# A change to a kernel

A Trainium2 kernel in raw Bass. Each change is traced through the code before it is run; then its result is given, and at the end why.

## The inputs

From the reference program:

~~~python
kernel_name = 'mk_prb_d2_jaxref_r4_2d0a06'
~~~

The reference program's inputs, by name, type and shape:

~~~text
L0_attn_seq_embeddings: float32 [8, 1024, 256]
L0_attn_in_proj_w: float32 [1024, 256]
L0_attn_conv_w: float32 [512, 1, 4]
L0_attn_conv_b: float32 [512]
L0_attn_x_proj_w: float32 [96, 512]
L0_attn_dt_proj_w: float32 [512, 64]
L0_attn_dt_proj_b: float32 [512]
L0_attn_A_log: float32 [512, 16]
L0_attn_D: float32 [512]
L0_attn_out_proj_w: float32 [256, 512]
L0_attn_ffn_w1: float32 [1024, 256]
L0_attn_ffn_b1: float32 [1024]
L0_attn_ffn_w2: float32 [256, 1024]
L0_attn_ffn_b2: float32 [256]
L0_ffn_scores: float32 [1024, 8]
L0_ffn_expert_weights: float32 [1024, 2]
L0_ffn_top_experts: int32 [1024, 2]
L0_ffn_w1: float32 [256, 2048]
L0_ffn_w2: float32 [2048, 256]
L1_attn_qkv_w: float32 [256, 768]
L1_attn_qkv_b: float32 [768]
L1_attn_w1_write: float32 [256, 64]
L1_attn_w2_write: float32 [256, 64]
L1_attn_w1_read: float32 [256, 64]
L1_attn_w2_read: float32 [256, 64]
L1_attn_memv_w: float32 [256, 256]
L1_attn_memv_b: float32 [256]
L1_attn_memg_w: float32 [256, 16]
L1_attn_memg_b: float32 [16]
L1_attn_mem_scale: float32 [16]
L1_attn_out_w: float32 [256, 256]
L1_attn_out_b: float32 [256]
L1_attn_J: float32 [6, 6]
L1_attn_decays: float32 [16]
L1_ffn_W1: float32 [1024, 256]
L1_ffn_b1: float32 [1024]
L1_ffn_W2: float32 [256, 1024]
L1_ffn_b2: float32 [256]
L1_ffn_scale: float32 []
~~~

## The kernel

This version passes the check below. Parts that the changes do not touch are left out, as marked.

~~~python
from contextlib import ExitStack
import concourse.bass as bass
from concourse import mybir
F32 = mybir.dt.float32
F32R = mybir.dt.float32r
BF16 = mybir.dt.bfloat16
ALU = mybir.AluOpType
ACT = mybir.ActivationFunctionType
AX_X = mybir.AxisListType.X
P = 128
B, S, D = 8, 1024, 256
NT = S // P
KD = D // P
HALF = 512
NC = S // HALF
TC = HALF // P
DI, NS, DTR, NCONV = 512, 16, 64, 4
# ... lines 18 to 21 left out
H, DH, NG = 16, 16, 8
VC = 2 * (DH + 1)
VW = 64
SLOTS = 4
VP = 32
NPQ = 21
FCH = 3
FR = 7 * H
# ... lines 30 to 37 left out
def columns(layout):
    at, out = 0, {}
# ... lines 40 to 47 left out
    plan, owner, count = {}, {}, {"a": 0, "v": 0}
    for n, (name, banks, drainers) in enumerate(units):
        need = {"a": 0, "v": 0}
        for bank in banks:
            for who, k in owner.get(bank, {}).items():
                need[who] = max(need[who], k)
        for who in drainers:
            count[who] += 1
        for bank in banks:
            owner[bank] = {who: count[who] for who in drainers}
        assert name not in plan
        plan[name] = (banks, n + 1, need, dict(owner[banks[0]]))
# ... lines 60 to 81 left out
MD = MI // ND
STEPS = ND * NS * MD
# ... lines 84 to 133 left out
def side_times():
    at, out = 0.0, []
    for i in range(NH + 2):
        at = max(at, float(i * STEPS))
        for unit in side_units(i):
            long = PASSES[unit[0]] / PER_STEP
            edge = (int(at) // (NS * MD) + 1) * NS * MD
            if long > 1 and at + long > edge + 0.5:
                at = edge + 1.0
# ... lines 143 to 145 left out
def put(table, at, task, end=NH * STEPS):
# ... lines 147 to 210 left out
def layer1_names():
    out = [(("1",) + u, "a") for u in LN_UNITS]
    for t in range(NT):
        out += [(("pa", t), "av"), (("pb", t), "av")]
    out += [(("lt", c), "a") for c in range(NC)]
    out += [(("jw", c), "a") for c in range(NC)]
    for ch in range(FCH):
# ... lines 218 to 224 stand in the diff
    return [(jt, ch) for ch in range(NC) for jt in range(TC * (ch + 1))]
def max_width(it, ch):
    return min(HALF, (it + 1) * P - ch * HALF)
def exp_width(jt, ch):
    return min(HALF, (ch + 1) * HALF - jt * P)
def attention_events():
    sm = [("sm", g, it, ch) for g in range(NG) for it, ch in max_chunks()]
    st = [("st", g, jt, ch) for g in range(NG) for jt, ch in exp_chunks()]
    per_max, per_exp = len(max_chunks()), len(exp_chunks())
    ev, turn = [], []
    def maxima(i):
        if i < len(sm):
            ev.append(sm[i])
        if 0 < i - ROWS_LAG < len(sm) and (i - ROWS_LAG + 1) % per_max == 0:
# ... lines 239 to 244 stand in the diff
        if 0 <= u - PV_LAG < len(st) and (u - PV_LAG) % 2:
            _, g, jt, ch = st[u - PV_LAG]
            ev.append(("pv", g, jt, ch))
            if jt == TC * (ch + 1) - 1:
                turn.append((u + 1, ("turn", g, ch)))
                if ch == NC - 1:
                    turn.append((u + 1 + TURN_LAG, ("ot", g)))
# ... lines 252 to 254 left out
    return ev
def exps_plan():
    plan, at = [], 0
    for _, _, jt, ch in EXPS:
        width = 2 * exp_width(jt, ch)
        if at + width > RING_COLS:
            at = 0
        need = max([n // 2 + 1 for n, (a, w, _) in enumerate(plan) if a < at + width and at < a + w], default=0)
# ... lines 263 to 269 stand in the diff
EVENTS = attention_events()
EXPS = [e for e in EVENTS if e[0] == "st"]
RING_COLS = 4 * S
EXPS_AT = exps_plan()
LAST_MAX = ("sm", NG - 1, NT - 1, NC - 1)
WIDE = [[4, 5], [6, 7], [0, 1]]
# ... lines 276 to 282 stand in the diff
    out = [(("zt", k, c), "a") for c in range(NC) for k in range(KD)]
    out += [(("e1", k, c), "v") for k in range(KD) for c in range(NC)]
    out += [(("e2", q), "v") for q in range(MF // 2)]
    for c in range(NC):
        out += [(("g", c, m), "a") for m in range(MF)]
    return out
L0_PLAN = ring_plan(layer0_units())
ROW_PLAN = ring_plan(narrow(layer1_names()) + wide_units() + narrow(tail_names()))
def build(nc, x_in, w_in, p_in, moe1_in, moe2_in, resid, out):
    ctx = ExitStack()
    with ctx:
        def sb(name, shape, dt=F32, where=ctx):
            return where.enter_context(nc.sbuf_tensor(name, shape, dt))
        def sem(name):
            return ctx.enter_context(nc.semaphore(name))
# ... lines 298 to 301 left out
        def place(at, *buffers):
            views = []
            for name, shape, *dt in buffers:
                views.append(nc.alloc_sbuf_tensor_at(name, shape, dt[0] if dt else F32, offset=at))
                n = 4
                for extent in shape[1:]:
                    n *= extent
                at += -(-n // 32) * 32
            assert at <= arena_end, (at, arena_end)
            return views + [at]
        def param(name):
            a, b = P_AT[name]
            return p_all[:, a:b]
        ident = param("ident")
# ... lines 316 to 330 left out
        xm1, delta1, du1, h0, _ = place(
            par1_at, ("xm1", [P, MI, HALF]), ("delta1", [P, MI, HALF]), ("du1", [P, MI, HALF]), ("h0", [P, MF, HALF]))
        yT, _ = place(raw_at, ("yT", [P, MI, HALF]))
        moe2, moe_h, _ = place(par1_at, ("moe2", [P, ME, D]), ("moe_h", [P, 3, HALF]))
        moe1, _ = place(par1_at + 3 * MI * HALF * 4, ("moe1", [P, KD, ME * P]))
        xm, delta, du, gate = (xm0, xm1), (delta0, delta1), (du0, du1), (gate0, gate1)
        w_up0 = w_mlp0[:, 0:KD * FF].rearrange("p (k n) -> p k n", k=KD)
        w_down0 = w_mlp0[:, KD * FF:].rearrange("p (k n) -> p k n", k=MF)
# ... lines 339 to 359 stand in the diff
        parts = [parts0, parts1]
        pt1, pt2, outer, _ = place(
            body_at, ("pt1", [P, NT, 2 * 4 * H]), ("pt2", [P, NT, 2 * 4 * H]), ("outer", [P, 2, 2 * H, 4, 4]))
        lines, norm, linesT, jlines, _ = place(
            parts1_at, ("lines", [P, NT, 2 * H, 6]), ("norm", [P, NT * 2 * H]), ("linesT", [6 * H, S]),
            ("jlines", [P, NT, H, 6]))
        feat_w, feat_r, gsum, prod, gate_in, mem_in, gate8, _ = place(
            features_at, ("feat_w", [P, NT, NPQ * H]), ("feat_r", [P, NT, NPQ * H]), ("gsum", [FR, 2, S + 1]),
            ("prod", [P, FCH, S]), ("gate_in", [P, NT, H]), ("mem_in", [P, NT, H]), ("gate8", [P, NT]))
        exps, oT, _ = place(features_at, ("exps", [P, RING_COLS]), ("oT", [P, S]))
# ... lines 370 to 428 left out
        setup1_a = sem("setup1_a")
# ... lines 430 to 436 left out
        ring_filled = sem("ring_filled")
        drained_a = sem("drained_a")
# ... lines 439 to 451 left out
        lines_sqrt = sem("lines_sqrt")
        lines_done = sem("lines_done")
        feat_w_done = sem("feat_w_done")
        feat_r_done = sem("feat_r_done")
        sig_done = sem("sig_done")
        gates_read = sem("gates_read")
        maxed = sem("maxed")
# ... lines 459 to 464 stand in the diff
        setup1_p = sem("setup1_p")
        q_in = [sem(f"q_in{g}") for g in range(NG)]
        k_in = [sem(f"k_in{g}") for g in range(NG)]
        neg_in = [sem(f"neg_in{g}") for g in range(NG)]
# ... lines 469 to 475 stand in the diff
                nc.tensor.wait_ge(drained_a, need["a"])
            if need["v"]:
                nc.tensor.wait_ge(drained_v, need["v"])
            return ps[:, banks[0]:banks[-1] + 1, :].rearrange("p b n -> p (b n)")
        def full(eng, plan, unit):
            banks, ready, _, _ = plan[unit]
            eng.wait_ge(ring_filled, ready)
            return ps[:, banks[0]:banks[-1] + 1, :].rearrange("p b n -> p (b n)")
        def drained(eng, plan, unit, who):
            eng.wait_ge(drained_a if who == "a" else drained_v, plan[unit][3][who])
        chain = {"v": 0, "a": 0, "p": 0}
        def link(who, ins):
            chain[who] += 1
            signal = {"v": chain_v, "a": chain_a, "p": chain_p}[who]
            ins.then_inc(signal, 1)
            {"v": nc.vector, "a": nc.scalar, "p": nc.gpsimd}[who].wait_ge(signal, chain[who])
# ... lines 492 to 506 left out
        def products(eng, dst, c6):
            by_q = dst[:, :, :].rearrange("p t (q h) -> p t q h", h=H)
            at = 0
# ... lines 510 to 516 left out
        block = ctx.enter_context(nc.Block())
        @block.sync
        def _(sp):
# ... lines 520 to 569 left out
            for b in range(B):
# ... lines 571 to 579 left out
                if b + 1 < B:
                    sp.wait_ge(rows_in, 160)
                    drained(sp, ROW_PLAN, ("1", "xt", NC - 1, KD - 1), "a")
# ... lines 583 to 586 left out
                def stack(g):
                    group = g // 4
                    q_hi, q_lo, k_hi, k_lo = parts[group]
                    for i in range(2):
                        for who in "av":
                            drained(sp, ROW_PLAN, ("qk", group, i, 1), who)
                    if g >= SLOTS:
                        full(sp, ROW_PLAN, last_exp(g - SLOTS))
                    if g >= SLOTS or b:
                        for row in (48, 112):
                            sp.dma_start(qs[row:row + 2, g % SLOTS, :].bitcast(F32), zero_rows.bitcast(F32))\
                              .then_inc(q_in[g], 16)
                    for half in range(2):
                        for hi, lo, dst, signal, order in ((q_hi, q_lo, qs, q_in, "hhl"),
                                                           (k_hi, k_lo, ks, k_in, "hlh")):
                            j = 2 * (g % 4) + half
                            for r, part in enumerate(order):
                                src = hi if part == "h" else lo
                                row = 64 * half + DH * r
                                sp.dma_start(dst[row:row + DH, g % SLOTS, :].bitcast(F32),
                                             src[DH * j:DH * (j + 1), :].bitcast(F32)).then_inc(signal[g], 16)
                def maxima_rows(g):
# ... lines 609 to 616 stand in the diff
                stack(2)
                stack(3)
                maxima_rows(1)
                for g in range(2, NG):
                    maxima_rows(g)
                    if g + 2 < NG:
                        stack(g + 2)
                for i in range(NT // 2):
                    sp.wait_ge(out_sum, i + 1)
                    sp.dma_start(out[b, 2 * i * P:(2 * i + 2) * P, :].rearrange("(t p) d -> p t d", p=P),
                                 done[:, i, :, :]).then_inc(out_left, 16)
                sp.wait_ge(out_left, 16 * (NT // 2))
                end_round(sp, b + 2, leader=True)
        @block.tensor
        def _(pe):
            mm, tp = nc.tensor.matmul, nc.tensor.transpose
            def mlp_down(plan, unit, tag_hidden, down, first, last_one):
                drained(pe, plan, unit, "a")
# ... lines 635 to 638 left out
            def side(unit):
# ... lines 640 to 647 left out
                elif kind == "xm":
                    m = unit[2]
                    drained(pe, L0_PLAN, ("xt", j // NC, j % NC, KD - 1), "a")
# ... lines 651 to 654 left out
                elif kind == "cv":
                    m = unit[2]
                    drained(pe, L0_PLAN, ("xm", j, m), "a")
# ... lines 658 to 660 left out
                elif kind == "res":
                    t = unit[2]
                    w = weight("in", KD)
                    at = (j % NC) * HALF + t * P
# ... lines 665 to 716 left out
            for i in range(NC * ME + 1):
                if i < NC * ME:
# ... lines 719 to 726 left out
                    last.then_inc(ring_filled, 1)
# ... lines 728 to 734 left out
            def add_y(j, e, u, d):
                slot = piece_of(j, e, u, d) % W_SLOTS
                for t in range(TC):
                    last = mm(acc_tile(t)[:, d * P:(d + 1) * P], heavy[:, slot, t * P:(t + 1) * P], ident,
                              is_transpose=True, start=(u == 0 and d == 0 and t % 2 == 0), stop=(u == NS),
                              skip_group_check=True)
# ... lines 741 to 756 left out
            def attention(b):
# ... lines 758 to 761 left out
                for e in EVENTS:
                    kind, g = e[0], e[1]
                    if kind == "sm":
                        it, ch = e[2], e[3]
                        both = claim(plan, e)
                        if it == 0:
                            pe.wait_ge(q_in[g], 96 if g < SLOTS and b == 0 else 128)
                            pe.wait_ge(k_in[g], 96)
                        n, diagonal = max_width(it, ch), it // TC == ch
                        for i in range(2):
                            head = slice(i * 64, i * 64 + 64)
                            last = mm(both[:, i * HALF:i * HALF + n], qs[head, g % SLOTS, it * P:(it + 1) * P],
# ... lines 774 to 809 stand in the diff
                            jt = e[2] - 1 + parity
                            at, n = EXPS_AT[u][0], exp_width(jt, ch)
                            into = slice((ch + 1) * HALF - n, (ch + 1) * HALF)
                            for i in range(2):
                                tile = VP * (2 * parity + i)
                                last = mm(pv_acc[tile:tile + VP, into], vals[:, jt, 2 * g + i, :],
                                          exps[:, at + i * n:at + (i + 1) * n], start=jt < 2,
                                          stop=jt >= TC * (ch + 1) - 2, skip_group_check=True)
                            u += 1
                        last.then_inc(pt_read, 1)
                    elif kind == "ot":
# ... lines 821 to 829 stand in the diff
                for unit in LN_UNITS:
                    _, c, k = unit
                    bank = claim(plan, ("1",) + unit)
                    if b == 0:
                        pe.wait_ge(xn_done, TC * (c + 1))
                    for tt in range(TC):
                        last = tp(bank[:, tt * P:(tt + 1) * P], xn1[:, TC * c + tt, k * P:(k + 1) * P], ident)
                    last.then_inc(ring_filled, 1)
                ta, tb = weight("ta", KD), weight("tb", KD)
                for t in range(NT):
                    if t % TC == 0:
                        drained(pe, plan, ("1", "xt", t // TC, 1), "a")
# ... lines 842 to 844 left out
                    last.then_inc(ring_filled, 1)
                    bank = claim(plan, ("pb", t))
                    for k in range(KD):
                        mm(bank[:, 0:D], xT[:, k, tokens(t)], tb[:, k, 0:D], start=(k == 0), stop=(k == KD - 1),
                           skip_group_check=True)
# ... lines 850 to 852 left out
                    last.then_inc(ring_filled, 1)
                for c in range(NC):
                    bank = claim(plan, ("lt", c))
                    pe.wait_ge(lines_done, 1)
# ... lines 857 to 859 left out
                    last.then_inc(ring_filled, 1)
                for c in range(NC):
                    bank = claim(plan, ("jw", c))
                    drained(pe, plan, ("lt", c), "a")
# ... lines 864 to 866 left out
                    last.then_inc(ring_filled, 1)
                pe.wait_ge(feat_r_done, 1)
                pe.wait_ge(feat_w_done, 1)
                for ch in range(FCH):
                    for c in range(NC):
                        for name, feat in (("fw", feat_w), ("fr", feat_r)):
                            bank = claim(plan, (name, ch, c))
                            for tt in range(TC):
                                last = tp(bank[0:FR, tt * P:(tt + 1) * P],
                                          feat[:, TC * c + tt, ch * FR:(ch + 1) * FR], ident)
                            last.then_inc(ring_filled, 1)
                w = weight("qk", KD)
                for g in range(2):
                    for i in range(2):
                        for c in range(NC):
                            bank = claim(plan, ("qk", g, i, c))
                            for k in range(KD):
# ... lines 884 to 897 stand in the diff
                        bank = claim(plan, ("zt", k, c))
                        pe.wait_ge(z_done, 1)
                        for tt in range(TC):
                            last = tp(bank[:, tt * P:(tt + 1) * P], z[:, TC * c + tt, k * P:(k + 1) * P], ident)
                        last.then_inc(ring_filled, 1)
                pe.wait_ge(rows_in, 160)
                for k in range(KD):
                    for c in range(NC):
                        bank = claim(plan, ("e1", k, c))
                        mm(bank, odd[0:4, k * P:(k + 1) * P], even[0:4, c * HALF:(c + 1) * HALF],
                           start=True, stop=True).then_inc(ring_filled, 1)
                by_c = even[:, :].rearrange("e (r i c) -> e c r i", r=4, c=4)
                for q in range(MF // 2):
# ... lines 911 to 914 left out
                    last.then_inc(ring_filled, 1)
                for c in range(NC):
                    if c:
                        pe.wait_ge(acc_read, 2 * c)
                    else:
                        drained(pe, plan, last_exp(NG - 1), "a")
                        drained(pe, plan, LAST_MAX, "v")
                    drained(pe, plan, ("zt", 1, c), "a")
                    for tt in range(TC):
                        for k in range(KD):
                            mm(acc_tile(tt), zT[:, k, (TC * c + tt) * P:(TC * c + tt + 1) * P],
                               weight("out", KD)[:, k, :], start=(tt % 2 == 0 and k == 0), stop=False,
                               skip_group_check=True)
                    drained(pe, plan, ("e2", MF // 2 - 1), "v")
                    for m in range(MF + 1):
                        if m < MF:
                            bank = claim(plan, ("g", c, m))
                            for k in range(KD):
                                last = mm(bank, g1[:, k, m * P:(m + 1) * P], xT[:, k, tokens(TC * c, HALF)],
                                          start=(k == 0), stop=(k == KD - 1))
                            last.then_inc(ring_filled, 1)
                        if m:
                            mlp_down(plan, ("g", c, m - 1), h1[:, (MF * c + m - 1) % 3, :], g2[:, m - 1, :], False,
                                     m == MF)
            pe.wait_ge(weights1_in, 16)
            pe.wait_ge(setup1_a, 3)
            pe.wait_ge(setup1_v, 2)
            for b in range(B):
                layer1(b)
                end_round(pe, b + 2)
        @block.scalar
        def _(act):
            def f(out_, in_, func, **kw):
                return nc.scalar.activation(out_, in_, func, **kw)
            act.wait_ge(params_in, 16)
# ... lines 950 to 953 left out
            f(neg_a[:, :], param("alog"), ACT.Exp).then_inc(setup_a, 1)
            act.wait_ge(setup_a, 2)
            f(neg_a[:, :], neg_a[:, :], ACT.Copy, scale=-1.0).then_inc(setup_a, 1)
# ... lines 957 to 961 left out
            def drain(unit):
                kind, j = unit[0], unit[1]
                bank = full(act, L0_PLAN, unit)
                if kind == "xt":
                    c, k = unit[2], unit[3]
                    f(xT0[:, k, c * HALF:(c + 1) * HALF], bank, ACT.Copy).then_inc(drained_a, 1)
                elif kind == "xm":
                    m = unit[2]
                    if m == 0 and j % NC == 0:
                        f(raw[:, :, 0:NCONV - 1], ident[:, 0:MI * (NCONV - 1)].rearrange("p (m k) -> p m k", m=MI),
                          ACT.Copy, scale=0.0).then_inc(pad_done, 1)
                    elif m == 0:
                        act.wait_ge(tail_done, j // NC + 1)
                        f(raw[:, :, 0:NCONV - 1], tail[:, :, :], ACT.Copy).then_inc(pad_done, 1)
                    f(raw[:, m, NCONV - 1:], bank, ACT.Copy).then_inc(drained_a, 1)
                    if m == MI - 1 and j % NC == 0:
                        drained(act, L0_PLAN, unit, "a")
                        if j:
                            act.wait_ge(pad_done, j)
                        f(tail[:, :, :], raw[:, :, HALF:], ACT.Copy).then_inc(tail_done, 1)
                elif kind == "cv":
# ... lines 983 to 985 left out
                    f(xm[j % 2][:, m, :], bank, ACT.Identity, bias=param("convb")[:, m:m + 1]).then_inc(drained_a, 1)
                elif kind == "res":
                    f(gate[j % 2][:, unit[2], :], bank, ACT.Copy).then_inc(drained_a, 1)
# ... lines 989 to 1008 left out
            def task_of(task):
# ... lines 1010 to 1019 left out
                elif kind == "gelu":
                    drained(act, L0_PLAN, ("h", j, MF - 1), "a")
# ... lines 1022 to 1025 left out
                elif kind == "deviation":
                    drained(act, L0_PLAN, ("var", j), "v")
# ... lines 1028 to 1049 left out
            drained(act, L0_PLAN, ("moe", NC - 1, ME - 1), "a")
            banks = len(DECAY_BANKS)
            for k in range(NH * STEPS):
# ... lines 1053 to 1057 left out
                if k >= banks:
                    old = k - banks
                    act.wait_ge(weighed, old + 1)
                    if old // STEPS % NC == 0:
                        f(carry[:, old // (NS * MD) % ND, old // MD % NS, old % MD:old % MD + 1],
                          state_bank(old)[:, HALF - 1:HALF], ACT.Copy).then_inc(carried, 1)
                        act.wait_ge(carried, old // (NC * STEPS) * STEPS + old % STEPS + 1)
                f(state_bank(k), delta[j % 2][:, e * MD + d, :], ACT.Exp,
                  scale=neg_a[:, (e * MD + d) * NS + n:(e * MD + d) * NS + n + 1]).then_inc(decay_done, 1)
            for task in ACT_AT[NH * STEPS]:
# ... lines 1068 to 1075 stand in the diff
            deviation(1)
            def keep_xT(plan, prefix):
                for unit in LN_UNITS:
                    _, c, k = unit
                    bank = full(act, plan, prefix + unit)
                    f(xT[:, k, tokens(TC * c, HALF)], bank, ACT.Copy).then_inc(drained_a, 1)
            def hidden(plan, tag, c, n_hidden, func, bias, dst, base):
                for m in range(n_hidden):
                    bank = full(act, plan, (tag, c, m))
                    if base + m >= 3:
                        act.wait_ge(h_read, base + m - 2)
                    kw = {"bias": bias[:, m:m + 1]} if bias is not None else {}
                    f(dst[:, (base + m) % 3, :], bank, func, **kw).then_inc(drained_a, 1)
            def attention():
                plan = ROW_PLAN
                u = added = 0
                for e in EVENTS:
                    if e[0] == "mt":
                        g = e[1]
# ... lines 1095 to 1107 stand in the diff
                    elif e[0] == "pv":
                        added += 1
                    elif e[0] == "turn":
                        g, ch = e[1], e[2]
                        half = slice(ch * HALF, (ch + 1) * HALF)
                        act.wait_ge(pt_read, added)
                        if g and ch == 0:
                            full(act, plan, ("ot", g - 1))
                        f(oT[:, half], pv_acc[:, half], ACT.Copy).then_inc(oT_done, 1)
            def layer1(b):
                plan = ROW_PLAN
                keep_xT(plan, ("1",))
                for t in range(NT):
                    bank = full(act, plan, ("pa", t))
                    f(pt1[:, t, 64:128], bank[:, D:D + 64], ACT.Copy).then_inc(tap_done, 1)
                    f(pt2[:, t, :], bank[:, D + 64:D + 192], ACT.Copy).then_inc(drained_a, 1)
                    bank = full(act, plan, ("pb", t))
                    f(pt1[:, t, 0:64], bank[:, D:D + 64], ACT.Copy).then_inc(drained_a, 1)
                act.wait_ge(lines_sq, 1)
                f(norm[:, :], norm[:, :], ACT.Sqrt).then_inc(lines_sqrt, 1)
                for c in range(NC):
                    bank = full(act, plan, ("lt", c))
                    f(linesT[:, c * HALF:(c + 1) * HALF], bank[0:6 * H, :], ACT.Copy).then_inc(drained_a, 1)
                for c in range(NC):
                    bank = full(act, plan, ("jw", c))
                    f(jlines[:, TC * c:TC * (c + 1), :, :].rearrange("p t h j -> p (t h j)"), bank[:, 0:TC * 6 * H],
                      ACT.Copy).then_inc(drained_a, 1)
                def keep_hi(g):
                    for i, hi in enumerate((parts[g][0], parts[g][2])):
                        for c in range(NC):
                            bank = full(act, plan, ("qk", g, i, c))
                            f(hi[:, c * HALF:(c + 1) * HALF], bank, ACT.Identity,
# ... lines 1140 to 1149 stand in the diff
                        bank = full(act, plan, ("zt", k, c))
                        f(zT[:, k, c * HALF:(c + 1) * HALF], bank, ACT.Copy).then_inc(drained_a, 1)
                if b + 1 < B:
                    deviation(2 if b == 0 else 1)
                for c in range(NC):
                    hidden(plan, "g", c, MF, ACT.Gelu, param("gb1"), h1, MF * c)
# ... lines 1156 to 1159 left out
        def _(dve):
# ... lines 1161 to 1163 left out
            V.tensor_tensor(ew_sum[:, :], ew[:, :, 0], ew[:, :, 1], ALU.add).then_inc(setup_v, 1)
            def row_task(task):
# ... lines 1166 to 1179 left out
                elif kind == "guard":
                    dve.wait_ge(spread_done, b + 1)
                    dve.wait_ge(norm_done, NT * b)
                    V.tensor_scalar(ln_rstd[:, :], ln_mv[:, :, 1], EPS, None, ALU.add).then_inc(guard_done, 1)
                elif kind == "scale":
                    dve.wait_ge(root_done, b + 1)
                    V.reciprocal(ln_rstd[:, :], ln_rstd[:, :]).then_inc(scale_done, 1)
# ... lines 1187 to 1239 left out
            for c in range(NC):
                dve.wait_ge(h_read, ME * (c + 1))
                for tt in range(TC):
                    t = TC * c + tt
                    ins = V.scalar_tensor_tensor(mix[:, t, :], acc_tile(tt), ew_sum[:, t:t + 1], mix[:, t, :],
# ... lines 1245 to 1255 left out
            def gate_pair(j, e):
                dve.wait_ge(piece_added, piece_of(j, e + 1, 0, 0))
                dve.wait_ge(gate_silu, j + 1)
                for t in range(TC):
                    part = of_pair(gate[j % 2][:, t, :], e)
# ... lines 1261 to 1298 left out
            def line_coordinates(t):
                dve.wait_ge(outer_done, t + 1)
                o = outer[:, t % 2]
                at = 0
# ... lines 1303 to 1307 left out
            def keep_lo(g):
                for i, (hi, lo) in enumerate((parts[g][0:2], parts[g][2:4])):
                    for c in range(NC):
                        bank = full(dve, ROW_PLAN, ("qk", g, i, c))
                        drained(dve, ROW_PLAN, ("qk", g, i, c), "a")
# ... lines 1313 to 1316 left out
            def memory():
                plan = ROW_PLAN
                V.memset(gsum[:, :, 0:1], 0.0)
                for t in range(NT):
                    bank = full(dve, plan, ("pa", t))
                    drained(dve, plan, ("pa", t), "a")
                    V.tensor_tensor(vals[:, t, :, 0:DH], bank[:, 0:D].rearrange("p (h d) -> p h d", h=H),
                                    param("vb").rearrange("p (h d) -> p h d", h=H), ALU.add).then_inc(vals_done, 1)
# ... lines 1325 to 1327 left out
                    drained(dve, plan, ("pb", t), "a")
                    V.tensor_tensor(z[:, t, :], bank[:, 0:D], param("mvb"), ALU.add).then_inc(drained_v, 1)
# ... lines 1330 to 1338 left out
                dve.wait_ge(lines_sqrt, 1)
                link("v", V.tensor_scalar(norm[:, :], norm[:, :], 1e-12, None, ALU.max))
                link("v", V.reciprocal(norm[:, :], norm[:, :]))
                V.tensor_tensor(lines[:, :, :, :].rearrange(flat), lines[:, :, :, :].rearrange(flat),
                                norm[:, :].unsqueeze(2).broadcast_to([P, NT * 2 * H, 6]), ALU.mult)\
                    .then_inc(lines_done, 1)
                drained(dve, plan, ("jw", NC - 1), "a")
                products(V, feat_w, jlines[:, :, :, :]).then_inc(feat_w_done, 1)
                dve.wait_ge(feat_w_done, 1)
                rate = param("decay")[0:FR, :]
                for ch in range(FCH):
                    for c in range(NC):
                        bank = full(dve, plan, ("fw", ch, c))
                        g = gsum[:, ch % 2]
                        V.tensor_tensor_scan(g[:, 1 + c * HALF:1 + (c + 1) * HALF],
                                             rate.broadcast_to([FR, HALF]), bank[0:FR, :],
                                             g[:, HALF:HALF + 1] if c else 0.0, ALU.mult, ALU.add)\
                            .then_inc(drained_v, 1)
                        drained(dve, plan, ("fw", ch, c), "v")
                        bank = full(dve, plan, ("fr", ch, c))
                        V.scalar_tensor_tensor(prod[0:FR, ch, c * HALF:(c + 1) * HALF], g[:, c * HALF:(c + 1) * HALF],
# ... lines 1360 to 1368 stand in the diff
                link("v", V.tensor_scalar(gate8[:, :], gate8[:, :], 1.0 / H, None, ALU.mult))
                for t in range(NT):
                    last = V.tensor_scalar(z[:, t, :], z[:, t, :], gate8[:, t:t + 1], None, ALU.mult)
                last.then_inc(gates_read, 1)
                dve.wait_ge(gates_read, 1)
            def attention():
                plan = ROW_PLAN
                for e in EVENTS:
                    kind = e[0]
                    if kind == "sm":
                        g, it, ch = e[1:]
# ... lines 1380 to 1404 stand in the diff
            def layer1(b):
                plan = ROW_PLAN
                memory()
                attention()
                scale = param("scale")
                w1, w2 = weight("g1", KD), weight("g2", MF)
# ... lines 1411 to 1416 left out
                for q in range(MF // 2):
                    bank = full(dve, plan, ("e2", q))
                    V.scalar_tensor_tensor(g2[:, 2 * q:2 * q + 2, :], bank.rearrange("p (k n) -> p k n", k=2), scale,
                                           w2[:, 2 * q:2 * q + 2, :], ALU.mult, ALU.add).then_inc(drained_v, 1)
# ... lines 1421 to 1426 left out
                for c in range(NC):
                    dve.wait_ge(h_read, MF * (c + 1))
                    for a in range(2):
                        i = 2 * c + a
                        V.tensor_tensor(done[:, i, :, :], ps[:, a, :].rearrange("p (t d) -> p t d", t=2),
                                        x_row[:, 2 * i:2 * i + 2, :], ALU.add).then_inc(out_sum, 1)
                        dve.wait_ge(out_sum, i + 1)
# ... lines 1434 to 1440 left out
        def _(pool):
            G = nc.gpsimd
            def row_task(task):
# ... lines 1444 to 1452 left out
                else:
# ... lines 1454 to 1456 left out
                    G.tensor_tensor(mix[:, two, :], mix[:, two, :], x_row0[:, two, :], ALU.add).then_inc(joined, 1)
            for e in range(ND):
                row_task(("du", 0, e))
            for g in range(NH * GROUPS):
# ... lines 1461 to 1467 left out
                G.tensor_tensor(drive[:, g % DRIVE_SLOTS, :, :], du[j % 2][:, e * MD:(e + 1) * MD, :],
                                wide(bc_wide[:, g % BC_SLOTS, 0, :], MD), ALU.mult).then_inc(driven, 1)
                if n == 0:
                    for d in range(MD):
# ... lines 1472 to 1474 left out
                        G.tensor_scalar(heavy[:, piece % W_SLOTS, :], xm[j % 2][:, m, :], param("dskip")[:, m:m + 1],
                                        None, ALU.mult).then_inc(skip_done, 1)
            for task in POOL_AT[NH * GROUPS]:
                row_task(task)
            end_round(pool, 1)
            def setup():
                link("p", G.memset(zero_rows.bitcast(F32), 0.0))
# ... lines 1482 to 1492 stand in the diff
                if b == 0:
                    setup()
                G.memset(odd_hi, 0.0)
                G.memset(even, 0.0).then_inc(l1_clear, 1)
                for t in range(NT):
                    drained(pool, plan, ("pb", t), "a")
                    if t >= 2:
                        pool.wait_ge(lines_read, t - 1)
                    a = pt1[:, t, :].rearrange("p (l i) -> p l i", i=4)
                    b = pt2[:, t, :].rearrange("p (l i) -> p l i", i=4)
                    G.tensor_tensor(outer[:, t % 2], a.unsqueeze(3).broadcast_to([P, 2 * H, 4, 4]),
                                    b.unsqueeze(2).broadcast_to([P, 2 * H, 4, 4]), ALU.mult)\
# ... lines 1505 to 1510 stand in the diff
def _slices(w):
    k = w.shape[0] // P
    return w.reshape(k, P, -1).transpose(1, 0, 2).reshape(P, -1)
def _cols(v):
    return v.reshape(-1, P).T
def kernel(**inputs):
# ... lines 1517 to 1540 left out
    sumpq = np.zeros((P, FCH, H), f32)
# ... lines 1542 to 1545 left out
    pick = np.zeros((P, 2 * NS), f32)
    for n in range(2 * NS):
        pick[n, n] = pick[2 * NS + n, n] = 1.0
# ... lines 1549 to 1585 left out
~~~

## The check

Each version is built for the chip and then run in the instruction-level simulator with its race detector on. The run must end, and the outputs must be finite and agree with the reference within bounds. A version can fail by a data race, a semaphore race, a deadlock, NaN or inf, wrong values, a read of memory that it has not written, or a refusal by the build. The simulator fills memory that was never written with NaN and refuses most reads of bytes that still belong to an earlier tile.

## Change 1, to the kernel above

~~~diff
--- before.py
+++ after.py
@@ -218,7 +218,7 @@
         for c in range(NC):
             out += [(("fw", ch, c), "v"), (("fr", ch, c), "v")]
     out += [(("qk", g, i, c), "av") for g in range(2) for i in range(2) for c in range(NC)]
-    return out + [(("ms",), "v")]
+    return out
 def max_chunks():
     return [(it, ch) for it in range(NT) for ch in range(it // TC + 1)]
 def exp_chunks():
@@ -239,6 +239,10 @@
             ev.append(("mt", (i - ROWS_LAG) // per_max))
     for i in range(MAX_LEAD):
         maxima(i)
+        if i == MS_AT:
+            ev.append(("ms", 0))
+        if i == MS_AT + 2:
+            ev.append(("gate", 0))
     for u in range(len(st) + PV_LAG + TURN_LAG + 1):
         if u < len(st):
             ev.append(st[u])
@@ -263,7 +267,8 @@
         plan.append((at, width, need))
         at += width
     return plan
-MAX_LEAD = 20
+MAX_LEAD = 16
+MS_AT = 9
 ROWS_LAG = 2
 PV_LAG = 3
 TURN_LAG = 2
@@ -276,7 +281,7 @@
 def last_exp(g):
     return ("st", g, NT - 1, NC - 1)
 def wide_units():
-    who = {"sm": "v", "st": "a", "mt": "av", "ot": "v"}
+    who = {"sm": "v", "st": "a", "mt": "av", "ot": "v", "ms": "v"}
     units = [e for e in EVENTS if e[0] in who]
     return [(e, WIDE[i % 3], who[e[0]]) for i, e in enumerate(units)]
 def tail_names():
@@ -339,21 +344,21 @@
         bc_dram = nc.dram_tensor("bc_dram", (NH, NS, 2, HALF), F32, kind="Internal").ap()
         (w_l1, x_row, xn1, xT, ident_b, mask_b, out_bias, ln1_stats, ln1_mv, ln1_rstd, l1_at) = place(
             arena_at, ("w_l1", [P, W_COLS - L0_COLS]), ("x_row", [P, NT, D]), ("xn1", [P, NT, D]),
-            ("xT", [P, KD, S + 1]), ("ident_b", [P, P], BF16), ("mask_b", [P, 2, P], BF16), ("out_bias", [P, D]),
+            ("xT", [P, KD, S + 1]), ("ident_b", [P, P], BF16), ("mask_b", [P, P], BF16), ("out_bias", [P, D]),
             ("ln1_stats", [P, NT, 6]), ("ln1_mv", [P, NT, 2]), ("ln1_rstd", [P, NT]))
         assert arena_at + 4 * (W_COLS - L0_COLS) <= after_scan
         def weight(name, k=None):
             a, b = W_AT[name]
             v = w_l0[:, a:b] if b <= L0_COLS else w_l1[:, a - L0_COLS:b - L0_COLS]
             return v if k is None else v.rearrange("p (k n) -> p k n", k=k)
-        (vals, z, rows, rden, seq, smax, smax2, sel4, qs, ks, body_at) = place(
+        (vals, z, rows, rden, seq, smax, smax2, total, neg, qs, ks, body_at) = place(
             l1_at, ("vals", [P, NT, H, VP]), ("z", [P, NT, D]), ("rows", [P, 2, S], F32R),
-            ("rden", [P, NT, 2]), ("seq", [P, NT, 2, DH]), ("smax", [P, NT, H]),
-            ("smax2", [P, NT - TC, 2, NC]), ("sel4", [P, VC]), ("qs", [P, SLOTS, S], F32R),
+            ("rden", [P, NT, 2]), ("seq", [P, NT, 2, DH]), ("smax", [P, H, NT]),
+            ("smax2", [P, 2, NT - TC, NC]), ("total", [P, NT, 2, DH + 1]), ("neg", [2 * NT, 2, P], F32R), ("qs", [P, SLOTS, S], F32R),
             ("ks", [P, SLOTS, S], F32R))
         even, odd, odd_hi = (rows[0:8, 0, :].bitcast(F32), rows[0:8, 1, 0:D].bitcast(F32),
                              rows[0:8, 1, D:2 * D].bitcast(F32))
-        neg_hi, neg_lo = rows[32:34, 0, :], rows[32:34, 1, :]
+        neg_hi, neg_lo = neg[:, 0, :], neg[:, 1, :]
         zero_rows = rows[64:66, 0, :]
         *parts0, parts1_at = place(body_at, *[(f"part0{i}", [P, S], F32R) for i in range(4)])
         *parts1, features_at = place(parts1_at, *[(f"part1{i}", [P, S], F32R) for i in range(4)])
@@ -459,6 +464,7 @@
         pt_read = sem("pt_read")
         vals_done = sem("vals_done")
         oT_done = sem("oT_done")
+        masked = sem("masked")
         z_done = sem("z_done")
         out_sum = sem("out_sum")
         out_left = sem("out_left")
@@ -469,7 +475,7 @@
         per_round = [
             x_loaded, chain_v, chain_a, chain_p, ring_filled, drained_a, drained_v, xn_done, ln_var, ln_sqrt, resid_in,
             tap_done, h_read, acc_read, l1_clear, rows_in, outer_done, lines_read, lines_sq,
-            lines_sqrt, gates_read, lines_done, feat_w_done, feat_r_done, sig_done, maxed, pt_read, vals_done, oT_done, z_done, out_sum, out_left] + q_in + k_in + neg_in
+            lines_sqrt, gates_read, lines_done, feat_w_done, feat_r_done, sig_done, maxed, pt_read, masked, vals_done, oT_done, z_done, out_sum, out_left] + q_in + k_in + neg_in
         def claim(plan, unit):
             banks, _, need, _ = plan[unit]
             if need["a"]:
@@ -609,8 +615,8 @@
                     for who in "av":
                         drained(sp, ROW_PLAN, ("mt", g), who)
                     for row, part in ((48, neg_hi), (49, neg_lo)):
-                        sp.dma_start(qs[row:128:64, g % SLOTS, :].bitcast(F32), part.bitcast(F32))\
-                          .then_inc(neg_in[g], 16)
+                        sp.dma_start(qs[row:128:64, g % SLOTS, :].bitcast(F32).rearrange("h (i t) -> h i t", i=NT),
+                                     part.bitcast(F32)).then_inc(neg_in[g], 16)
                 stack(0)
                 stack(1)
                 maxima_rows(0)
@@ -774,36 +780,43 @@
                                       ks[head, g % SLOTS, ch * HALF:ch * HALF + n], start=True, stop=not diagonal,
                                       skip_group_check=True)
                         for i in range(2) if diagonal else ():
-                            last = mm(both[:, i * HALF + n - P:i * HALF + n], ident_b[:, :], mask_b[:, 0, :],
+                            last = mm(both[:, i * HALF + n - P:i * HALF + n], ident_b[:, :], mask_b[:, :],
                                       start=False, stop=True, skip_group_check=True)
+                        last.then_inc(ring_filled, 1)
+                    elif kind == "ms":
+                        bank = claim(plan, e)
+                        drained(pe, plan, ("fr", FCH - 1, NC - 1), "v")
+                        pick = param("sumpq").rearrange("p (c h) -> p c h", c=FCH)
+                        for t in range(NT):
+                            for ch in range(FCH):
+                                last = mm(bank[:, t * H:(t + 1) * H], prod[0:FR, ch, t * P:(t + 1) * P],
+                                          pick[0:FR, ch, :], start=(ch == 0), stop=(ch == FCH - 1))
                         last.then_inc(ring_filled, 1)
                     elif kind == "mt":
                         both = claim(plan, e)
                         pe.wait_ge(maxed, g + 1)
-                        for it in range(NT):
-                            last = tp(both[0:2, it * P:(it + 1) * P], smax[:, it, 2 * g:2 * g + 2], ident)
-                        last.then_inc(ring_filled, 1)
+                        tp(both[0:2 * NT, 0:P], smax[:, 2 * g:2 * g + 2, :].rearrange("p h i -> p (h i)"), ident)\
+                            .then_inc(ring_filled, 1)
                     elif kind == "st":
                         jt, ch = e[2], e[3]
                         both = claim(plan, e)
                         if jt == 0 and ch == 0:
                             pe.wait_ge(neg_in[g], 32)
-                        n, diagonal = exp_width(jt, ch), jt // TC == ch
+                        n = exp_width(jt, ch)
                         at = (ch + 1) * HALF - n
                         for i in range(2):
                             head = slice(i * 64, i * 64 + 64)
                             last = mm(both[:, i * HALF:i * HALF + n], ks[head, g % SLOTS, jt * P:(jt + 1) * P],
-                                      qs[head, g % SLOTS, at:at + n], start=True, stop=not diagonal,
+                                      qs[head, g % SLOTS, at:at + n], start=True, stop=True,
                                       skip_group_check=True)
-                        for i in range(2) if diagonal else ():
-                            last = mm(both[:, i * HALF:i * HALF + P], ident_b[:, :], mask_b[:, 1, :], start=False,
-                                      stop=True, skip_group_check=True)
                         last.then_inc(ring_filled, 1)
                     elif kind == "pv":
                         ch = e[3]
                         if u == 0:
                             pe.wait_ge(vals_done, NT)
                         drained(pe, plan, ("st",) + e[1:], "a")
+                        if e[2] // TC == ch:
+                            pe.wait_ge(masked, NT * e[1] + e[2] + 1)
                         if e[2] == 1 and g:
                             pe.wait_ge(oT_done, NC * (g - 1) + ch + 1)
                         for parity in range(2):
@@ -821,9 +834,7 @@
                         both = claim(plan, e)
                         pe.wait_ge(oT_done, NC * (g + 1))
                         for t in range(NT):
-                            used = VW if t == 0 else P
-                            last = mm(both[:, t * VC:(t + 1) * VC], oT[0:used, t * P:(t + 1) * P], sel4[0:used, :],
-                                      start=(t == 0), stop=(t == NT - 1), skip_group_check=True)
+                            last = tp(both[:, t * P:(t + 1) * P], oT[:, t * P:(t + 1) * P], ident)
                         last.then_inc(ring_filled, 1)
             def layer1(b):
                 plan = ROW_PLAN
@@ -884,14 +895,6 @@
                                 last = mm(bank, w[:, k, i * D + g * P:i * D + (g + 1) * P],
                                           xT[:, k, tokens(TC * c, HALF)], start=(k == 0), stop=(k == KD - 1))
                             last.then_inc(ring_filled, 1)
-                bank = claim(plan, ("ms",))
-                drained(pe, plan, ("fr", FCH - 1, NC - 1), "v")
-                pick = param("sumpq").rearrange("p (c h) -> p c h", c=FCH)
-                for t in range(NT):
-                    for ch in range(FCH):
-                        last = mm(bank[:, t * H:(t + 1) * H], prod[0:FR, ch, t * P:(t + 1) * P], pick[0:FR, ch, :],
-                                  start=(ch == 0), stop=(ch == FCH - 1))
-                last.then_inc(ring_filled, 1)
                 attention(b)
                 for c in range(NC):
                     for k in range(KD):
@@ -1068,8 +1071,7 @@
                 task_of(task)
             end_round(act, 1)
             f(ident_b[:, :], ident, ACT.Copy).then_inc(setup1_a, 1)
-            f(mask_b[:, 0, :], param("mask"), ACT.Copy).then_inc(setup1_a, 1)
-            f(mask_b[:, 1, :], param("maskt"), ACT.Copy).then_inc(setup1_a, 1)
+            f(mask_b[:, :], param("mask"), ACT.Copy).then_inc(setup1_a, 1)
             def deviation(n):
                 act.wait_ge(ln_var, n)
                 f(ln1_rstd[:, :], ln1_rstd[:, :], ACT.Sqrt).then_inc(ln_sqrt, 1)
@@ -1095,13 +1097,19 @@
                         both = full(act, plan, e)
                         if g:
                             act.wait_ge(neg_in[g - 1], 32)
-                        f(neg_hi, both[0:2, :], ACT.Copy, scale=-1.0).then_inc(drained_a, 1)
+                        f(neg_hi, both[0:2 * NT, 0:P], ACT.Copy, scale=-1.0).then_inc(drained_a, 1)
+                    elif e[0] == "ms":
+                        drained(act, plan, e, "v")
+                        f(mem_in[:, :, :], mem_in[:, :, :], ACT.Sigmoid).then_inc(sig_done, 1)
+                        f(gate_in[:, :, :], gate_in[:, :, :], ACT.Sigmoid).then_inc(sig_done, 1)
                     elif e[0] == "st":
                         n = exp_width(e[2], e[3])
                         both = full(act, plan, e).rearrange("p (i n) -> p i n", i=2)
                         at, width, used = EXPS_AT[u]
                         if used:
                             act.wait_ge(pt_read, used)
+                        if u == 0:
+                            act.wait_ge(gates_read, 1)
                         f(exps[:, at:at + width].rearrange("p (i n) -> p i n", i=2), both[:, :, 0:n], ACT.Exp,
                           scale=float(DH) ** -0.5).then_inc(drained_a, 1)
                         u += 1
@@ -1140,10 +1148,6 @@
                               bias=param("qkb")[:, 2 * i + g:2 * i + g + 1]).then_inc(drained_a, 1)
                 keep_hi(0)
                 keep_hi(1)
-                drained(act, plan, ("ms",), "v")
-                f(mem_in[:, :, :], mem_in[:, :, :], ACT.Sigmoid).then_inc(sig_done, 1)
-                f(gate_in[:, :, :], gate_in[:, :, :], ACT.Sigmoid).then_inc(sig_done, 1)
-                act.wait_ge(gates_read, 1)
                 attention()
                 for c in range(NC):
                     for k in range(KD):
@@ -1360,9 +1364,12 @@
                                                rate, bank[0:FR, :], ALU.mult, ALU.mult).then_inc(drained_v, 1)
                 keep_lo(0)
                 keep_lo(1)
-                bank = full(dve, plan, ("ms",))
+            def weigh_memory():
+                plan = ROW_PLAN
+                bank = full(dve, plan, ("ms", 0))
                 V.tensor_tensor(mem_in[:, :, :], bank[:, 0:NT * H].rearrange("p (t h) -> p t h", t=NT),
                                 wide(param("mscale"), NT), ALU.mult).then_inc(drained_v, 1)
+            def gate_memory():
                 dve.wait_ge(sig_done, 2)
                 link("v", V.tensor_tensor(mem_in[:, :, :], mem_in[:, :, :], gate_in[:, :, :], ALU.mult))
                 link("v", V.tensor_reduce(gate8[:, :], mem_in[:, :, :], AX_X, ALU.add))
@@ -1380,25 +1387,31 @@
                         both = full(dve, plan, e).rearrange("p (i n) -> p i n", i=2)[:, :, 0:max_width(it, ch)]
                         if it == TC and ch == 0 and g:
                             dve.wait_ge(maxed, g)
-                        into = smax[:, it, 2 * g:2 * g + 2] if it < TC else smax2[:, it - TC, :, ch]
+                        into = smax[:, 2 * g:2 * g + 2, it] if it < TC else smax2[:, :, it - TC, ch]
                         V.tensor_reduce(into, both, AX_X, ALU.max).then_inc(drained_v, 1)
                         if it == NT - 1 and ch == NC - 1:
                             drained(dve, plan, e, "v")
-                            V.tensor_reduce(smax[:, TC:, 2 * g:2 * g + 2], smax2[:, :, :, :], AX_X, ALU.max)\
+                            V.tensor_reduce(smax[:, 2 * g:2 * g + 2, TC:], smax2[:, :, :, :], AX_X, ALU.max)\
                                 .then_inc(maxed, 1)
+                    elif kind == "ms":
+                        weigh_memory()
+                    elif kind == "gate":
+                        gate_memory()
                     elif kind == "mt":
                         drained(dve, plan, e, "a")
-                        V.scalar_tensor_tensor(neg_lo, full(dve, plan, e)[0:2, :], -1.0,
+                        V.scalar_tensor_tensor(neg_lo, full(dve, plan, e)[0:2 * NT, 0:P], -1.0,
                                                neg_hi.bitcast(F32), ALU.mult, ALU.subtract)\
                             .then_inc(drained_v, 1)
                     elif kind == "ot":
                         g = e[1]
-                        bank = full(dve, plan, e)[:, 0:NT * VC].rearrange("p (t h d) -> p t h d", t=NT, h=2)
-                        link("v", V.reciprocal(rden[:, :, :], bank[:, :, :, DH]))
-                        V.tensor_tensor(seq[:, :, :, :], bank[:, :, :, 0:DH],
-                                        rden[:, :, :].unsqueeze(3).broadcast_to([P, NT, 2, DH]), ALU.mult)\
+                        bank = full(dve, plan, e).rearrange("p (t e h d) -> p t e h d", t=NT, e=2, h=2)[:, :, :, :, 0:DH + 1]
+                        V.tensor_copy(total[:, 0], bank[:, 0, 0])
+                        V.tensor_reduce(total[:, 1:], bank[:, 1:].rearrange("p t e h d -> p t h d e"), AX_X, ALU.add)\
                             .then_inc(drained_v, 1)
                         drained(dve, plan, e, "v")
+                        link("v", V.reciprocal(rden[:, :, :], total[:, :, :, DH]))
+                        link("v", V.tensor_tensor(seq[:, :, :, :], total[:, :, :, 0:DH],
+                                                  rden[:, :, :].unsqueeze(3).broadcast_to([P, NT, 2, DH]), ALU.mult))
                         part = z[:, :, g * 2 * DH:(g + 1) * 2 * DH]
                         last = V.tensor_tensor(part, part, seq[:, :, :, :].rearrange("p t h d -> p t (h d)"), ALU.add)
                 last.then_inc(z_done, 1)
@@ -1482,11 +1495,7 @@
                 G.memset(qs[:, :, :].bitcast(F32), 0.0)
                 G.memset(ks[:, :, :].bitcast(F32), 1.0)
                 G.memset(vals[:, :, :, DH], 1.0)
-                G.memset(vals[:, :, :, DH + 1:], 0.0)
-                for i in range(2):
-                    last = G.tensor_tensor(sel4[:, i * (DH + 1):(i + 1) * (DH + 1)],
-                                           ident[:, VP * i:VP * i + DH + 1],
-                                           ident[:, VW + VP * i:VW + VP * i + DH + 1], ALU.add)
+                last = G.memset(vals[:, :, :, DH + 1:], 0.0)
                 last.then_inc(setup1_p, 1)
             def layer1(b):
                 plan = ROW_PLAN
@@ -1505,6 +1514,15 @@
                         .then_inc(outer_done, 1)
                 pool.wait_ge(lines_done, 1)
                 products(G, feat_r, lines[:, :, H:2 * H, :]).then_inc(feat_r_done, 1)
+                for u, e in enumerate(EXPS):
+                    jt, ch = e[2], e[3]
+                    if jt // TC == ch:
+                        zero = 0.0
+                        n = exp_width(jt, ch)
+                        drained(pool, plan, e, "a")
+                        block = exps[:, EXPS_AT[u][0]:EXPS_AT[u][0] + 2 * n].rearrange("p (i n) -> p i n", i=2)[:, :, 0:P]
+                        G.affine_select(block, block, [[0, 2], [1, P]], ALU.is_ge, zero, base=0, channel_multiplier=-1)\
+                            .then_inc(masked, 1)
             for b in range(B):
                 layer1(b)
                 end_round(pool, b + 2)
~~~

### Trace

1. The hunks, in order.
- `layer1_names` drops `("ms",)`. `attention_events` adds `("ms", 0)` at i = 9 and `("gate", 0)` at i = 11. `MAX_LEAD` goes from 20 to 16. `wide_units` gives "ms" drainer "v".
- `mask_b` becomes [P, P]. `sel4` leaves; `total` and `neg` [16, 2, 128] arrive. `smax` is [P, H, NT] and `smax2` [P, 2, 4, 2]. `neg_hi` and `neg_lo` move from `rows` to `neg`.
- Semaphore `masked` is added, also to `per_round`.
- SP: `maxima_rows` copies 16 partitions of 128 into rows 48 and 112 (and 49, 113) of `qs`.
- PE: the diagonal mask uses `mask_b[:, :]`; "ms" moves into the events; "mt" becomes one transpose; "st" loses its mask matmul; "pv" waits on `masked`; "ot" becomes eight transposes.
- ACT: set-up goes from two mask copies to one; "mt" is narrower; the sigmoids move to "ms"; the `gates_read` wait moves to u == 0.
- DVE: `memory` is split; the smax indices change; "ot" sums the two parities into `total`.
- Pool: no `sel4` in set-up; `affine_select` runs on each diagonal block of `exps`.

2. Event positions. NT = 8 and TC = 4, so `max_chunks` has 4·1 + 4·2 = 12 entries. "mt" for g = 0 needs (i − 2 + 1) % 12 == 0, so i = 13. The order is therefore sm 0..9, ms, sm 10, 11, gate, sm 12, 13, mt 0, and on to sm 15. All of it precedes the first "st".

3. Does moving "ms" create a wait cycle? PE fills ms after `drained(..., ("fr", FCH - 1, NC - 1), "v")`, which DVE increments in `memory()`, before its attention. DVE then runs `weigh_memory`, waiting only on the fill. ACT waits for DVE's ms drain and raises `sig_done` twice. DVE at "gate" waits for `sig_done` 2, and ACT has no earlier event that needs DVE's gate. `gates_read` is incremented in the printed tail of `gate_memory` before DVE needs anything from "st". This closes without a cycle.

4. Does `exps` overwrite live memory? It holds 4096·4 = 16384 bytes from `features_at`. `feat_w` takes 8·336·4 = 10752 bytes and `feat_r` the same, up to 21504. `oT` ends at 20480. `gsum`, `prod`, `gate_in`, `mem_in` and `gate8` lie above that. The features were transposed into PSUM before "fr" was drained, and the first exponential still waits on `gates_read`. No live byte is hit.

5. Counting `masked`. Diagonal units are jt 0..3 in ch 0 and jt 4..7 in ch 1, eight per pair. Pool has made 8g + jt + 1 increments after (g, jt). "pv" at g = 0, jt = 1 waits for 2; at g = 3, jt = 5 for 30; at g = 7, jt = 7 for 64. In ch 1 with jt = 1 there is no diagonal block and no wait. Pool itself waits `drained(pool, plan, e, "a")`. Slot reuse by ACT waits on `pt_read`, which follows PV, which follows `masked`. The order is complete.

6. The select. Its value is t − p with compare `is_ge`, so queries at or after the key are kept. The first P columns of a diagonal exp block start at query jt·P, because `at = (ch + 1) * HALF - n` and n = (ch + 1)·512 − jt·128. The kept triangle is the right one. The operand is in SBUF, which Pool may access.

7. The maxima path. `smax[:, 2g:2g+2, :]` flattens to 16 contiguous columns in order h·8 + i, and the transpose writes `both[0:16, 0:128]`. The destination "h (i t) -> h i t" walks [2, 8, 128] in the same order as 16 rows of 128. The steps inside a row of `qs` are column steps, so partitions come from dim 0 on both sides. The ranks differ, three against two. Whether the builder accepts that is not on the printed lines, and the Trainium skill does not say. WAR on `neg`: ACT waits `neg_in[g - 1]` for 32, two DMAs of 16, before rewriting `neg_hi`; `neg_lo` follows through the ACT drain.

8. "ot". Each transpose fills 128 columns, eight fill both banks, and columns split as e·64 + h·32 + d with VP = 32. Query tile 0 has no odd-parity key block, so rows 64..127 there are stale. `total[:, 0]` copies only e = 0, and `total[:, 1:]` reduces over e, so the stale half is never summed. The reduce input has four free dims (7, 2, 17, 2), which fits the 4-D operand layout the Trainium skill gives on its SBUF page. `rden` and `seq` follow a drain wait and `link`. The final add into z follows the second link.

9. Space. Added: `total` 8·34·4 = 1088 and `neg` 2·128·4 = 1024. Removed: `mask_b` 256 and `sel4` 136, padded to 160. Net growth is 1696 bytes; the arena limit is in lines left out, so no total can be formed.

10. Removed set-up work, with its waits. Before the change ACT made three increments: `ident_b`, `mask_b[:, 0, :]` and `mask_b[:, 1, :]`, each with `.then_inc(setup1_a, 1)`. After it there are two: `f(ident_b[:, :], ident, ACT.Copy).then_inc(setup1_a, 1)` and `f(mask_b[:, :], param("mask"), ACT.Copy).then_inc(setup1_a, 1)`. The consumer, outside every hunk, is PE's `pe.wait_ge(setup1_a, 3)`, just before `for b in range(B): layer1(b)`. Can a third increment come from elsewhere? No other printed line increments `setup1_a`, and the three old copies account exactly for the 3. The four lines left out at the end of the scalar function have room for its batch loop, its `end_round` and the next decorator. The semaphore therefore stops at 2.

11. Following that stop. PE never enters `layer1(0)` and never transposes `xn1`, so `ring_filled` gets no layer-1 increment. ACT stops in `keep_xT` at its first `full`. DVE stops in `memory()` at `full(dve, plan, ("pa", 0))`. Pool stops at `drained(pool, plan, ("pb", 0), "a")`. SP stops at its first drained wait in `stack(0)`. Nothing in that set can raise `setup1_a`, and `setup1_a` is not in `per_round`.

12. Remaining set-up counts. `last = G.memset(vals[:, :, :, DH + 1:], 0.0)` now carries the single `setup1_p` increment. `setup1_v` keeps its 2, as no DVE set-up line changed. Only `setup1_a` is out of balance.

13. Weighing. The missing increment holds PE on every schedule, before any new attention code executes. Only a build refusal could come earlier, through the DMA rank difference or the 1696 bytes of growth, and neither is shown to fail. The forecast is a hang at `pe.wait_ge(setup1_a, 3)`, with the semaphore at 2.

Verdict before the run: it deadlocks (chance of passing: 4 in 100).

### Result

The version deadlocked.

~~~text
DeadlockException: Deadlock detected!
simulate(): machine quiescent with 19 timeline(s) still parked — deadlock:
  core 0 I-13503: parked on SemWait { wait: SyncWait { sync_type: semaphore, id: 151, ant_name: Some("setup1_a"), wait_mode: sem_ge_imm, wait_value: Some(3), wait_reg: None }, receive_overhead_ns: 12 }
  core 0 I-2358: parked on SemWait { wait: SyncWait { sync_type: semaphore, id: 160, ant_name: Some("drained_a"), wait_mode: sem_ge_imm, wait_value: Some(4), wait_reg: None }, receive_overhead_ns: 0 }
  core 0 I-30955: parked on SemWait { wait: SyncWait { sync_type: semaphore, id: 159, ant_name: Some("ring_filled"), wait_mode: sem_ge_imm, wait_value: Some(1), wait_reg: None }, receive_overhead_ns: 8 }
[cut]
~~~

## Trying a fix

Steps 10 and 11 found this. I-13503 is parked on `setup1_a` for 3, a count only two mask and identity copies now feed; I-2358 (`drained_a`, 4) and I-30955 (`ring_filled`, 1) starve behind it. The other parked timelines are cut. The wait must ask for 2.

~~~diff
--- before.py
+++ after.py
@@ -941,5 +941,5 @@
                                      m == MF)
             pe.wait_ge(weights1_in, 16)
-            pe.wait_ge(setup1_a, 3)
+            pe.wait_ge(setup1_a, 2)
             pe.wait_ge(setup1_v, 2)
             for b in range(B):
~~~

Both remaining copies increment `setup1_a`, so a count of 2 still orders `ident_b` and `mask_b` before the first diagonal mask matmul, and PE enters `layer1(0)`. The run shows that the build accepted the space and the DMA ranks. What the hang hid is the new attention code: the `masked` counts, the `neg` layout and the parity sums. Recounted on the printed lines they agree, so a pass is likely. Chance of passing: 90 in 100.

The patched version passed the check.

The pass confirms that a wait for 2 ends the hang, and that the attention code behind it agrees with the reference within bounds. The patch cures the fault: both remaining set-up copies are still awaited, with no order added and no part of the change given up. No other printed wait on `setup1_a` needs mending. No run tested the other hunks alone, and the patched version was not run on a chip.

## Why change 1 failed

The rule comes from the code: a wait for at least a count must not ask for more than its producers still deliver, and, where nothing else orders them, it must ask for enough to cover the writes that the reader needs. Before the change, three set-up copies fed the wait for 3, so it held TensorE until the identity and both masks were written; the third copy has no reader left.

A chip would hang too (not run): the Trainium skill's page on debugging hangs lists unsatisfiable semaphore waits as a usual cause.

The trace in hindsight. Step 10 decided it, by counting two increments against the unchanged wait for 3.

Step 9 is false in "mask_b 256" and "Net growth is 1696 bytes". `place` starts at `n = 4` whatever the dtype, so `mask_b` shrinks by 512 bytes, and 1088 + 1024 − 512 − 160 gives 1440. Step 13 repeats 1696.

Step 11 is false in "SP stops at its first drained wait in `stack(0)`". With b = 0, SP's first printed `drained` wait is `drained(sp, ROW_PLAN, ("1", "xt", NC - 1, KD - 1), "a")`, ahead of `stack(0)`, and it is likely the parked wait for 4.

Step 9's space limit and step 10's tail of the scalar function rested on left-out lines. The simulation reached the deadlock, so the build accepted the space and step 7's DMA ranks. The patched version keeps both.

To carry over. When a change deletes an instruction that carries a semaphore increment, recount the remaining increments against every wait on that semaphore, including waits outside the diff.
